# A change to a kernel

A Trainium2 kernel in raw Bass. Each change is traced through the code before it is run; then its result is given, and at the end why.

## The inputs

From the reference program:

~~~python
kernel_name = 'mk_prb_d2_jaxref_r8_c2f5c0'
~~~

The reference program's inputs, by name, type and shape:

~~~text
L0_attn_x: float32 [4, 512, 256]
L0_attn_wq: float32 [256, 256]
L0_attn_bq: float32 [256]
L0_attn_wk: float32 [256, 256]
L0_attn_bk: float32 [256]
L0_attn_wv: float32 [256, 256]
L0_attn_bv: float32 [256]
L0_attn_wo: float32 [256, 256]
L0_attn_bo: float32 [256]
L0_ffn_router_weight: float32 [32, 256]
L0_ffn_e_bias: float32 [32]
L0_ffn_Wg: float32 [32, 176, 256]
L0_ffn_Wu: float32 [32, 176, 256]
L0_ffn_Wd: float32 [32, 256, 176]
L0_ffn_sWg: float32 [352, 256]
L0_ffn_sWu: float32 [352, 256]
L0_ffn_sWd: float32 [256, 352]
L1_attn_Wq: float32 [16, 256]
L1_attn_Wk: float32 [16, 256]
L1_attn_Wog: float32 [256, 256]
L1_attn_Wig: float32 [256, 256]
L1_attn_g_weight: float32 [256]
L1_ffn_gate_weight: float32 [8, 256]
L1_ffn_gate_w: float32 [8, 176, 256]
L1_ffn_up_w: float32 [8, 176, 256]
L1_ffn_down_w: float32 [8, 256, 176]
L1_ffn_sh_gate_w: float32 [352, 256]
L1_ffn_sh_up_w: float32 [352, 256]
L1_ffn_sh_down_w: float32 [256, 352]
~~~

## The kernel

This version passes the check below. Parts that the changes do not touch are left out, as marked.

~~~python
from contextlib import ExitStack
import numpy as np
import concourse.bass as bass
from concourse import mybir
F32 = mybir.dt.float32
F32R = mybir.dt.float32r
ALU = mybir.AluOpType
ACT = mybir.ActivationFunctionType
AX_X = mybir.AxisListType.X
P = 128
D = 256
KD = D // P
BATCH, SEQ = 4, 512
T = BATCH * SEQ
BLK = 512
NBLK = T // BLK
NT = T // P
HEAD = 16
LN_EPS = 1e-5
E0, G0, F0 = 32, 8, 176
TOPG0, TOPK0, SCALE0 = 4, 8, 2.5
E1, G1, F1 = 8, 4, 176
TOPG1, TOPK1 = 2, 2
SHARED = 2 * F0
TILES0 = -(-(E0 * F0 + SHARED) // P)
TILES1 = -(-(E1 * F1 + SHARED) // P)
KC0, KC1 = 2 * E0 + 1, 2 * E1 + 1
CH = 32
NCH = SEQ // CH
GLA_SCALE = float(HEAD) ** -0.5
C_ID, C_HEADS, C_CAUSAL, C_START, C_TRI = 0, P, 2 * P, 3 * P, 3 * P + SEQ
C_ALL = C_TRI + G0 * G0 + G1 * G1 + E1 * E1 + 2
C_EPS, C_TINY = C_ALL - 2, C_ALL - 1
C_HSEL = C_ALL
C_ALL += 2 * (D // HEAD)
TINY = 1e-8
V_BQ, V_BO, V_GW, V_ROUTE0 = 0, 2, 4, 6
V_ROUTE1 = V_ROUTE0 + KD * P
V_ALL = V_ROUTE1 + KD * P
KV_RING = 4
KV_LAG = 3
QUARTERS = 4
TOKENS_AT = 0
STD_AT = TOKENS_AT + QUARTERS
WIDTH_AT = STD_AT + 1
LOGITS_AT = WIDTH_AT + QUARTERS
ROUTE_AT = LOGITS_AT + 1
COMB_AT = ROUTE_AT + 6
# ... lines 49 to 55 stand in the diff
R_BKV, R_EB = 0, 2 * D
R_ALL = R_EB + E0
class Phase:
    def __init__(self, layer, half, first):
        self.layer, self.half, self.first = layer, half, first
        self.tiles = (TILES0, TILES1)[layer]
        self.kc = (KC0, KC1)[layer]
        self.pairs = (self.tiles - 1) // 2
        self.rest = self.tiles - 2 * self.pairs
        self.peel = {0: 1, 1: HALF_DONE // 4 + 1}.get(2 * layer + half, self.pairs)
        self.last = first + self.tiles
PHASES = []
for _layer in range(2):
    for _half in range(2):
        PHASES.append(Phase(_layer, _half, PHASES[-1].last if PHASES else 0))
ALL_TILES = PHASES[-1].last
FIRST_ASIDE = (2 * PHASES[1].first, 2 * PHASES[2].first)
def aside(ph, u):
    half = int(ph.layer == 1)
    return half, u - FIRST_ASIDE[half]
def needed(n):
    return not isinstance(n, int) or n > 0
def build(nc, x_t, x_nat, w_attn, vecs, rows, consts, w_gla, moe0, moe1, expand0, expand1, out_t):
    with ExitStack() as ctx:
        def sb(name, shape, dt=F32):
            return ctx.enter_context(nc.sbuf_tensor(name, shape, dt))
        def sem(name):
            return ctx.enter_context(nc.semaphore(name))
        def f(ap):
            return ap.bitcast(F32)
        banks = ctx.enter_context(nc.psum_tensor("banks", [P, 8, BLK], F32))
        bank = [banks[:, i, :] for i in range(8)]
        x = sb("x", [P, KD, T])
        xn = sb("xn", [P, KD, T])
        xn_hi = sb("xn_hi", [P, KD, T], F32R)
        xn_lo = sb("xn_lo", [P, KD, T], F32R)
        square = sb("square", [P, 2, KD, BLK])
        std = sb("std", [P, 2, BLK])
        x_tok = x[:].rearrange("p k (c j d) -> p (k c) j d", c=2, d=D)
        turned = square[:].rearrange("p a k n -> p (a k n)").rearrange("p (q j d) -> p q j d", j=2, d=D)
        bn = sb("bn", [P, NT, 6])
        mean_var = sb("mean_var", [P, NT, 2])
        rstd = sb("rstd", [P, NT])
        cst = sb("cst", [P, C_ALL])
        vec = sb("vec", [P, V_ALL])
        row = sb("row", [P, R_ALL])
        mean_w = sb("mean_w", [P, P])
        ones = sb("ones", [P, P])
        a_hi = sb("a_hi", [P, KD, 2, BLK], F32R)
        a_lo = sb("a_lo", [P, KD, 2, BLK], F32R)
        wo_hi = sb("wo_hi", [P, KD, D], F32R)
        wo_lo = sb("wo_lo", [P, KD, D], F32R)
        w_raw = sb("w_raw", [P, 2, 3 * D])
        w_gu_hi = sb("w_gu_hi", [P, 2, 2 * D], F32R)
        w_gu_lo = sb("w_gu_lo", [P, 2, 2 * D], F32R)
        w_dn_hi = sb("w_dn_hi", [P, 2, D], F32R)
        w_dn_lo = sb("w_dn_lo", [P, 2, D], F32R)
        e_raw = sb("e_raw", [P, 2, P])
        e_sel = sb("e_sel", [P, 2, P], F32R)
        zero = sb("zero", [P, P], F32R)
        gate = sb("gate", [P, 2, BLK])
        h_hi = sb("h_hi", [P, 2, BLK], F32R)
        h_lo = sb("h_lo", [P, 2, BLK], F32R)
        q_exp = gate
        state_hi, state_lo = (h[:].rearrange("p a n -> p (a n)")[:, 0:2 * SW].rearrange("p (h n) -> p h n", h=2)
                              for h in (h_hi, h_lo))
        a_nat = std[:].rearrange("p u (r n) -> p u r n", r=2)
        score = sb("score", [P, NT, E0])
        pick = sb("pick", [P, NT, E0])
        rep = sb("rep", [P, NT, E0])
        pair = [std[:, n, :].rearrange("p (j t g a) -> p j t g a", j=2, t=NT, g=G0) for n in range(2)]
        group = sb("group", [P, NT, G0])
        compare = [square[:, n].rearrange("p k n -> p (k n)") for n in range(2)]
        rank = sb("rank", [P, NT, G0])
        top = sb("top", [P, NT, 8])
        tot = sb("tot", [P, NT, 1])
        comb = sb("comb", [P, NT, KC0])
# ... lines 133 to 149 left out
        kq_hi = sb("kq_hi", [P, KD, 2, BATCH, P], F32R)
        kq_lo = sb("kq_lo", [P, KD, 2, BATCH, P], F32R)
        og_hi = sb("og_hi", [P, KD, 2 * D], F32R)
        og_lo = sb("og_lo", [P, KD, 2 * D], F32R)
        rec_q = sb("rec_q", [P, SEQ])
        rec_k = sb("rec_k", [P, SEQ])
        run = sb("run", [P, SEQ])
        q_bd = sb("q_bd", [P, NCH, BATCH, CH])
        k_bd = sb("k_bd", [P, NCH, BATCH, CH])
        e_bd = sb("e_bd", [P, NCH, BATCH, CH])
        x_chunk = sb("x_chunk", [P, 2, KD, BATCH, CH])
# ... lines 161 to 163 left out
        s_st = row[:, 0:2 * D].rearrange("p (j n) -> p j n", j=2)
# ... lines 165 to 205 left out
        state_clear = sem("state_clear")
# ... lines 207 to 226 left out
        gla_ready = sem("gla_ready")
        tokens_out = sem("tokens_out")
        softmax_exp = sem("softmax_exp")
        decays_done = sem("decays_done")
        rms_used = sem("rms_used")
        chunk_in = sem("chunk_in")
# ... lines 233 to 254 left out
        pool_chain = sem("pool_chain")
        block = ctx.enter_context(nc.Block())
        def blk(c):
            return slice(c * BLK, (c + 1) * BLK)
        @block.sync
        def _(sp):
# ... lines 261 to 273 left out
            def load_tile(ph, n, m):
                src, sel = ((moe0, expand0), (moe1, expand1))[ph.layer]
                sp.dma_start(w_raw[:, n % 2, :], src[m]).then_inc(raw_in[n % 2], 16)
                sp.dma_start(e_raw[0:ph.kc, n % 2, :], sel[m]).then_inc(raw_in[n % 2], 16)
            for ph in PHASES:
                if ph.layer == 1 and ph.half == 0:
                    sp.wait_ge(attn_done, BATCH)
# ... lines 281 to 287 left out
                with sp.Fori(0, (ph.tiles - 2) // 2) as i:
                    for j in range(2):
# ... lines 290 to 292 left out
                        src, sel = ((moe0, expand0), (moe1, expand1))[ph.layer]
                        b = n % 2
                        sp.dma_start(w_raw[:, b, :], src[bass.ds(2 * i + (2 + j), 1), :, :]
# ... lines 296 to 302 left out
                    load_tile(ph, n, ph.tiles - 1)
            for half in range(2):
                for a in range(4):
                    kd, c = a // 2, 2 * half + a % 2
                    sp.wait_ge(acc_read, 8 + 4 * half + a + 1)
                    if half == 0:
                        sp.wait_ge(y_added, c + 1)
                    sp.dma_start(out_t[:, kd, blk(c)], x[:, kd, blk(c)]).then_inc(stored, 16)
            sp.wait_ge(stored, 16 * 8)
        @block.gpsimd
        def _(pool):
            nc.gpsimd.memset(mean_w[:], 1.0 / D)
            nc.gpsimd.memset(ones[:], 1.0)
            nc.gpsimd.memset(state[:], 0.0).then_inc(const_made, 1)
            nc.gpsimd.memset(f(kv_hi[:, :, 2 * D:2 * D + 2]), 1.0).then_inc(const_made, 1)
            nc.gpsimd.memset(f(kv_lo[:, :, 2 * D:2 * D + 2]), 0.0).then_inc(const_made, 1)
            nc.gpsimd.memset(f(zero[:]), 0.0).then_inc(const_made, 1)
            pool.wait_ge(small_in, 16)
            parts = ((w0_hi[:, :, D:3 * D], w0_lo[:, :, D:3 * D], w0_raw[:, :, D:3 * D]),
                     (w0_hi[:, :, 0:D], w0_lo[:, :, 0:D], w0_raw[:, :, 0:D]),
                     (wo_hi[:], wo_lo[:], w0_raw[:, :, 3 * D:4 * D]))
            for n, (hi, lo, raw) in enumerate(parts):
                nc.gpsimd.tensor_copy(hi, raw).then_inc(small_hi_done, 1)
                pool.wait_ge(small_hi_done, n + 1)
                nc.gpsimd.tensor_tensor(lo, raw, f(hi), ALU.subtract).then_inc(small_lo_done, 1)
            def kv_low(t):
                pool.wait_ge(kv_hi_done, t + 1)
                if t >= KV_RING:
                    pool.wait_ge(state_mm, t - KV_RING + 1)
                nc.gpsimd.tensor_tensor(kv_lo[:, t % KV_RING, 0:2 * D], kv[:, t % KV_RING, :],
                                        f(kv_hi[:, t % KV_RING, 0:2 * D]), ALU.subtract).then_inc(kv_lo_done, 1)
            def q_low(b):
                for m in range(2):
                    pool.wait_ge(q_hi_done, 2 * b + m + 1)
                    if b >= 1:
                        pool.wait_ge(ratio_mm, 2 * b)
                    nc.gpsimd.tensor_tensor(q_lo[:, m, :], qf[:, m, :], f(q_hi[:, m, :]),
                                            ALU.subtract).then_inc(q_lo_done, 1)
            for t in range(NT + 2):
                if t < NT:
                    kv_low(t)
                if t % 4 == 1 and t >= 4:
                    q_low(t // 4 - 1)
            def norm_parts(half):
                for q in range(QUARTERS):
                    n = NBLK + QUARTERS * half + q + 1
                    cols = slice((8 * half + 2 * q) * P, (8 * half + 2 * q + 2) * P)
                    pool.wait_ge(normed, n)
                    nc.gpsimd.tensor_copy(xn_hi[:, :, cols], xn[:, :, cols]).then_inc(norm_hi, 1)
                    pool.wait_ge(norm_hi, n)
                    nc.gpsimd.tensor_tensor(xn_lo[:, :, cols], xn[:, :, cols], f(xn_hi[:, :, cols]),
                                            ALU.subtract).then_inc(norm_lo, 1)
            pool.wait_ge(attn_done, BATCH)
            for z in (q_bd[:], k_bd[:], e_bd[:], f(kq_hi[:]), f(kq_lo[:])):
                last = nc.gpsimd.memset(z, 0.0)
            last.then_inc(pool_chain, 1)
            norm_parts(0)
            pool.wait_ge(small_in, 32)
            nc.gpsimd.tensor_copy(og_hi[:], w1_raw[:, :, 2 * HEAD:]).then_inc(pool_chain, 1)
            pool.wait_ge(pool_chain, 2)
            raw = w1_raw[:, :, 0:2 * HEAD].rearrange("p k (w h) -> p k w h", w=2)
            for b in range(BATCH):
                own = (slice(None), slice(None), slice(None), b, slice(32 * b, 32 * b + HEAD))
                nc.gpsimd.tensor_copy(kq_hi[own], raw).then_inc(pool_chain, 1)
            nc.gpsimd.tensor_tensor(og_lo[:], w1_raw[:, :, 2 * HEAD:], f(og_hi[:]), ALU.subtract)\
                .then_inc(small_lo_done, 1)
            pool.wait_ge(pool_chain, 2 + BATCH)
            for b in range(BATCH):
                own = (slice(None), slice(None), slice(None), b, slice(32 * b, 32 * b + HEAD))
                nc.gpsimd.tensor_tensor(kq_lo[own], raw, f(kq_hi[own]), ALU.subtract).then_inc(small_lo_done, 1)
            norm_parts(1)
            def chunk_values(i):
                if i >= 2:
                    pool.wait_ge(v_tp, i - 1)
                nc.gpsimd.tensor_copy(x_chunk[:, i % 2],
                                      xn[:].rearrange("p k (b c s) -> p c k b s", b=BATCH, s=CH)[:, i])\
                    .then_inc(chunk_in, 1)
# ... lines 380 to 397 stand in the diff
                if c < NBLK:
                    pool.wait_ge(o_hi_done, c + 1)
                    if c >= 2:
                        pool.wait_ge(go_mm, 2 * (c - 1))
                    nc.gpsimd.tensor_tensor(a_lo[:, :, c % 2, :], xn[:, :, blk(c)], f(a_hi[:, :, c % 2, :]),
                                            ALU.subtract).then_inc(o_lo_done, 1)
                if c >= 1:
                    pool.wait_ge(y_done, c)
                    nc.gpsimd.tensor_tensor(x[:, :, blk(c - 1)], x[:, :, blk(c - 1)], xn[:, :, blk(c - 1)],
                                            ALU.add).then_inc(y_added, 1)
        @block.tensor
        def _(pe):
            def three(out, w, wsl, m, msl, start, stop):
                (wh, wl), (mh, ml) = w, m
                pe.matmul(out, wh[wsl], mh[msl], start=start, stop=False, skip_group_check=True)
                pe.matmul(out, wh[wsl], ml[msl], start=False, stop=False, skip_group_check=True)
                return pe.matmul(out, wl[wsl], mh[msl], start=False, stop=stop, skip_group_check=True)
            XN = (xn_hi, xn_lo)
            W0, WO = (w0_hi, w0_lo), (wo_hi, wo_lo)
            KQ, OG = (kq_hi, kq_lo), (og_hi, og_lo)
            everything = slice(None)
            def to_width(c):
                pe.wait_ge(nat_normed, c + 1)
                if c >= 2:
                    pe.wait_ge(normed, c - 1)
                for k in range(KD):
                    for j in range(4):
                        mm = pe.transpose(bank[4 + 2 * (c % 2) + k][:, j * P:(j + 1) * P],
                                          x_tok[:, c, j, k * P:(k + 1) * P], cst[:, C_ID:C_ID + P])
                mm.then_inc(norm_tp, 1)
            def logits(tiles, to, n_e, v0):
                for t in tiles:
                    at = t % 8 * n_e
                    for k in range(KD):
                        mm = pe.matmul(to[:, at:at + P], xn[:, k, t * P:(t + 1) * P],
                                       vec[:, v0 + k * P:v0 + (k + 1) * P], start=k == 0, stop=k == 1)
                mm.then_inc(logits_done, 1)
            def logits0(c):
                pe.wait_ge(normed, c + 1)
                logits(range(4 * c, 4 * c + 4), bank[2 + c // 2], E0, V_ROUTE0)
            def combine_turn(c, kc, to):
                for j in range(4):
                    mm = pe.transpose(to[0:kc, j * P:(j + 1) * P], comb[:, 4 * c + j, 0:kc], cst[:, C_ID:C_ID + P])
                mm.then_inc(comb_tp, 1)
            pe.wait_ge(const_in, 48)
            for c in range(NBLK):
                to_width(c)
                if c >= 1:
                    logits0(c - 1)
            logits0(NBLK - 1)
            pe.wait_ge(small_lo_done, 1)
            def kv_product(t):
                pe.wait_ge(norm_lo, t // 4 + 1)
                if t >= 2:
                    pe.wait_ge(kv_biased, t - 1)
                for k in range(KD):
                    mm = three(bank[t % 2][:], XN, (everything, k, slice(t * P, t * P + P)),
                               W0, (everything, k, slice(D, 3 * D)), k == 0, k == 1)
                mm.then_inc(kv_mm, 1)
            def query_product(b):
                for m in range(2):
                    u = 2 * b + m
                    if b >= 1:
                        pe.wait_ge(q_biased, u - 1)
                    if b >= 2:
                        pe.wait_ge(attn_done, b - 1)
                    for k in range(KD):
                        mm = three(bank[2 + m][:], W0, (everything, k, slice(m * P, m * P + P)),
                                   XN, (everything, k, blk(b)), k == 0, k == 1)
                    mm.then_inc(q_mm, 1)
            def state_product(t):
                b, j, r = t // 4, t % 4, t % KV_RING
                pe.wait_ge(kv_lo_done, t + 1)
                if t == 0:
                    pe.wait_ge(normed, NBLK)
                if j == 0 and b >= 1:
                    pe.wait_ge(state_masked, 2 * b)
                for hb in range(2):
                    mm = three(bank[4 + hb][:, 0:D + 2], (kv_hi, kv_lo), (everything, r, slice(hb * P, hb * P + P)),
                               (kv_hi, kv_lo), (everything, r, slice(D, 2 * D + 2)), j == 0, j == 3)
                mm.then_inc(state_mm, 1)
            def ratio_product(u):
# ... lines 480 to 483 left out
                for r in range(2):
                    toks = slice(((2 * u + r) % 4) * P, ((2 * u + r) % 4 + 1) * P)
# ... lines 486 to 489 left out
            def attn_turn(b):
                pe.wait_ge(attn_nat, 2 * b + 2)
                pe.wait_ge(q_biased, min(2 * b + 4, 2 * BATCH))
# ... lines 493 to 498 left out
            for t in range(NT + 6):
# ... lines 500 to 506 left out
                if j == 0 and 1 <= b <= BATCH:
                    if b == 1:
                        pe.wait_ge(score_done, 1)
                        pe.wait_ge(small_lo_done, 2)
                    query_product(b - 1)
                if j == 1 and b >= 2:
                    attn_turn(b - 2)
                if j == 2 and b == BATCH:
                    pe.wait_ge(kv_biased, NT)
                    pe.wait_ge(comb_done, 1)
                    for c in range(NBLK):
                        if c >= 2:
                            pe.wait_ge(comb_t_done, c - 1)
                        combine_turn(c, KC0, bank[c % 2])
                if j == 3 and b >= 1:
                    ratio_product(2 * (b - 1))
            side = bank[3]
            def turn_tokens(half, q):
                if q == 0:
                    pe.wait_ge(acc_read, 4 * (half + 1))
                    if half == 1:
                        pe.wait_ge(comb_t_done, NBLK + 2)
                else:
                    pe.wait_ge(tokens_out, QUARTERS * half + q)
                for j in range(2):
                    t = 8 * half + 2 * q + j
                    for k in range(KD):
                        mm = pe.transpose(side[:, j * D + k * P:j * D + (k + 1) * P],
                                          x[:, k, t * P:(t + 1) * P], cst[:, C_ID:C_ID + P])
                mm.then_inc(token_tp, 1)
            def turn_width(half, q):
                n = NBLK + QUARTERS * half + q
                pe.wait_ge(nat_normed, n + 1)
                if q == 0:
                    pe.wait_ge(tokens_out, QUARTERS * (half + 1))
                else:
                    pe.wait_ge(normed, n)
                for k in range(KD):
                    for j in range(2):
                        mm = pe.transpose(side[:, (2 * k + j) * P:(2 * k + j + 1) * P],
                                          turned[:, q, j, k * P:(k + 1) * P], cst[:, C_ID:C_ID + P])
                mm.then_inc(norm_tp, 1)
            def recurrence_product(w):
                pe.wait_ge(norm_lo, NBLK + 2 * QUARTERS)
                pe.wait_ge(small_lo_done, 4 + BATCH)
                if w == 0:
                    pe.wait_ge(score_done, 3)
                else:
                    pe.wait_ge(gla_act, 1)
                for b in range(BATCH):
                    for k in range(KD):
                        mm = three(side[:], KQ, (everything, k, w, b, everything),
                                   XN, (everything, k, blk(b)), b == 0 and k == 0, b == 3 and k == 1)
                mm.then_inc(gla_kq_mm, 1)
            def combine1(half, s):
                c = 2 * half + s
                pe.wait_ge(comb_done, 2 + half)
                if s == 1:
                    pe.wait_ge(comb_t_done, NBLK + c)
                elif half == 1:
                    pe.wait_ge(gla_act, 2)
                combine_turn(c, KC1, side)
            def chunk_front(i):
                pe.wait_ge(chunk_in, i + 1)
                if i == 0:
                    pe.wait_ge(gla_ready, 1)
                    pe.wait_ge(comb_t_done, 2 * NBLK)
                else:
                    pe.wait_ge(o_done, i)
                    pe.wait_ge(s_done, i)
                for k in range(KD):
                    pe.transpose(side[:, k * P:(k + 1) * P], x_chunk[:, i % 2, k].rearrange("p b s -> p (b s)"),
                                 cst[:, C_ID:C_ID + P])
                pe.transpose(side[:, D:D + P], e_bd[:, i].rearrange("p b s -> p (b s)"),
                             cst[:, C_ID:C_ID + P]).then_inc(v_tp, 1)
                pe.matmul(side[:, D + P:D + 2 * P], k_bd[:, i].rearrange("p b s -> p (b s)"),
                          q_bd[:, i].rearrange("p b s -> p (b s)"), start=True, stop=True).then_inc(sc_mm, 1)
            def chunk_back(i):
                pe.wait_ge(v_done, i + 1)
                pe.wait_ge(sc_done, i + 1)
                pe.matmul(side[:, 0:D], ke[:, i % 2, :], v_nat[:, i % 2, :], start=True, stop=True,
                          skip_group_check=True).then_inc(upd_mm, 1)
                for m in range(KD):
                    o = side[:, D + m * P:D + (m + 1) * P]
                    pe.matmul(o, v_nat[:, i % 2, m * P:(m + 1) * P], sc[:, i % 2, :], start=True, stop=False,
                              skip_group_check=True)
                    mm = pe.matmul(o, s_st[:, i % 2, m * P:(m + 1) * P],
                                   q_bd[:, i].rearrange("p b s -> p (b s)"), start=False, stop=True,
                                   skip_group_check=True)
                mm.then_inc(o_mm, 1)
            def mean_square(c):
                pe.wait_ge(osq_done, c + 1)
                if c == 0:
                    pe.wait_ge(s_done, NCH)
                for t in range(4 * c, 4 * c + 4):
                    j = t % 4
                    for k in range(KD):
                        mm = pe.matmul(side[:, t:t + P], square[:, c % 2, k, j * P:(j + 1) * P],
                                       mean_w[:], start=k == 0, stop=k == 1)
                mm.then_inc(ms_mm, 1)
            def spread(c):
                pe.wait_ge(diag_done, c + 1)
                if c == 0:
                    pe.wait_ge(rms_std, 1)
                else:
                    pe.wait_ge(go_silu, 2 * c)
                pe.matmul(side[:], ones[:], std[:, c % 2, :], start=True, stop=True).then_inc(spread_mm, 1)
            def gate_product(c, m):
                pe.wait_ge(o_lo_done, c + 1)
                if m == 0:
                    pe.wait_ge(rms_used, c + 1)
                else:
                    pe.wait_ge(go_silu, 2 * c + 1)
                for k in range(KD):
                    three(side[:], OG, (everything, k, slice(D + m * P, D + m * P + P)),
                          XN, (everything, k, blk(c)), k == 0, False)
                for k in range(KD):
                    mm = three(side[:], OG, (everything, k, slice(m * P, m * P + P)),
                               (a_hi, a_lo), (everything, k, c % 2, everything), False, k == 1)
                mm.then_inc(go_mm, 1)
            def step(half, n):
                if n < STD_AT:
                    turn_tokens(half, n - TOKENS_AT)
                elif WIDTH_AT <= n < LOGITS_AT:
                    turn_width(half, n - WIDTH_AT)
                elif n == LOGITS_AT:
                    pe.wait_ge(normed, NBLK + QUARTERS * (half + 1))
                    logits(range(8 * half, 8 * half + 8), side, E1, V_ROUTE1)
                elif COMB_AT <= n < HALF_DONE:
                    combine1(half, n - COMB_AT)
                elif half == 1 and KQ_AT <= n < KQ_AT + 2:
                    recurrence_product(n - KQ_AT)
                elif half == 1 and CHUNKS_AT <= n < MEAN_AT:
                    chunk_front(n - CHUNKS_AT)
                elif half == 1 and MEAN_AT <= n < OUT_AT:
                    mean_square(n - MEAN_AT)
                elif half == 1 and OUT_AT <= n < OUT_AT + 3 * NBLK:
                    c, part = (n - OUT_AT) // 3, (n - OUT_AT) % 3
                    if part == 0:
                        spread(c)
                    else:
                        gate_product(c, part - 1)
            def step_end(half, n):
                if half == 1 and CHUNKS_AT <= n < MEAN_AT:
                    chunk_back(n - CHUNKS_AT)
            def unit_front(ph, i, tb, ub, beside=False):
                par, s, u, tile = tb % 2, ub % 2, 4 * i + ub, 2 * i + tb
                toks = blk(2 * ph.half + s)
                pe.wait_ge(gu_lo_done, tile + 1)
                if needed(u):
                    pe.wait_ge(weighted, u)
                pe.matmul(bank[2][:], e_sel[0:ph.kc, par, :], comb_t[0:ph.kc, toks],
                          start=True, stop=True).then_inc(cw_mm, 1)
                if needed(u):
                    pe.wait_ge(silu_done, u)
                for k in range(KD):
                    mm = three(bank[0][:], (w_gu_hi, w_gu_lo), (everything, par, slice(k * P, k * P + P)),
                               XN, (everything, k, toks), k == 0, k == 1)
                mm.then_inc(gate_mm, 1)
                if beside:
# ... lines 667 to 669 left out
                for k in range(KD):
                    mm = three(bank[1][:], (w_gu_hi, w_gu_lo), (everything, par, slice(D + k * P, D + k * P + P)),
                               XN, (everything, k, toks), k == 0, k == 1)
                mm.then_inc(up_mm, 1)
            def unit_down(ph, i, tb, ub, last=False):
# ... lines 675 to 677 left out
                for m in range(KD):
                    mm = three(bank[4 + 2 * m + s][:], (w_dn_hi, w_dn_lo), (everything, par, slice(m * P, m * P + P)),
# ... lines 680 to 706 left out
            def begin0(half):
                def go():
                    pe.wait_ge(small_lo_done, 3)
                    pe.wait_ge(attn_lo_done, 2 * half + 2)
                    for m in range(KD):
                        for s in range(2):
                            if half == 1:
                                pe.wait_ge(acc_read, 2 * m + s + 1)
                            for k in range(KD):
                                three(bank[4 + 2 * m + s][:], WO, (everything, k, slice(m * P, m * P + P)),
# ... lines 717 to 728 left out
            pe.wait_ge(attn_nat, 2 * BATCH)
# ... lines 730 to 736 left out
        def _(act):
# ... lines 738 to 793 left out
            for t in range(NT + 6):
# ... lines 795 to 802 left out
                if j == 0 and 1 <= b <= BATCH:
                    queries_elu(b - 1)
                if j == 1 and 1 <= b <= BATCH:
# ... lines 806 to 808 left out
                if j == 2 and b == BATCH:
                    for c in range(NBLK):
                        comb_copy(c, c, KC0, bank[c % 2])
            act.wait_ge(attn_done, BATCH)
# ... lines 813 to 821 left out
            def o_out(i):
                act.wait_ge(o_mm, i + 1)
                act.wait_ge(s_done, i + 1)
                for m in range(KD):
                    cp = nc.scalar.copy(
                        xn[:, m, :].rearrange("p (b c s) -> p c b s", b=BATCH, s=CH)[:, i],
                        side[:, D + m * P:D + (m + 1) * P].rearrange("p (b s) -> p b s", b=BATCH))
                cp.then_inc(o_done, 1)
# ... lines 830 to 838 left out
            def step(half, n):
                eps = cst[:, C_EPS:C_EPS + 1]
                tiles = slice(8 * half, 8 * half + 8)
# ... lines 842 to 854 left out
                elif n == ROUTE_AT:
                    if half == 1:
                        act.wait_ge(gla_kq_mm, 1)
                        nc.scalar.activation(rec_q[:], side[:], ACT.Silu).then_inc(gla_act, 1)
# ... lines 859 to 864 left out
                elif half == 1 and n == KQ_AT + 1:
                    act.wait_ge(gla_kq_mm, 2)
                    nc.scalar.activation(rec_k[:], side[:], ACT.Sigmoid).then_inc(gla_act, 1)
                    act.wait_ge(gla_act, 2)
                    nc.scalar.activation(std[:, 0, :], rec_k[:], ACT.Sigmoid, scale=-1.0).then_inc(gla_act, 1)
                elif half == 1 and CHUNKS_AT <= n < MEAN_AT:
                    chunk_act(n - CHUNKS_AT)
# ... lines 872 to 880 left out
            def step_end(half, n):
                if half == 0:
                    return
                if CHUNKS_AT <= n < MEAN_AT:
                    o_out(n - CHUNKS_AT)
# ... lines 886 to 945 left out
        def _(dve):
# ... lines 947 to 1041 left out
            def route0(t):
# ... lines 1043 to 1059 left out
                elif t == 10:
                    combine_parts(slice(0, NT), rep[:], E0)
# ... lines 1062 to 1109 left out
                    dve.wait_ge(q_biased, 2 * b + m + 1)
                    v.scalar_tensor_tensor(out=qf[:, m, :], in0=q_exp[:, m, :], scalar=1.0,
                                           in1=qf[:, m, :], op0=ALU.min, op1=ALU.add).then_inc(q_full, 1)
            for t in range(NT + 6):
                b, j = t // 4, t % 4
                if j == 3 and b >= 1:
                    for hb in range(2):
                        state_low(2 * (b - 1) + hb)
                if j == 0 and b >= 2:
                    ratio(2 * (b - 2))
                if t < NT:
                    kv_bias_min(t)
                if 1 <= t <= NT:
                    kv_elu(t - 1)
                if j == 0 and b >= 2:
                    ratio(2 * (b - 2) + 1)
                if j == 1 and 1 <= b <= BATCH:
                    queries_elu(b - 1)
                if j == 2 and b >= 1:
                    for hb in range(2):
                        mask_state(2 * (b - 1) + hb)
                route0(t)
            for c in range(2):
                attn_low(c)
            side = bank[3]
            def route1(half, n):
                nt = NT // 2
                tiles = slice(nt * half, nt * half + nt)
                w8, ex, total = score[:, tiles, 0:E1], pick[:, tiles, 0:E1], tot[:, tiles]
                two = ex.rearrange("p t (g e) -> p t g e", g=G1)
                gr, masked, sel = group[:, tiles, 0:G1], rep[:, tiles, 0:E1], rep[:, tiles, E1:2 * E1]
                t1 = C_TRI + G0 * G0
                group_order = (gr, nt, G1, cst[:, t1:t1 + G1 * G1])
                expert_order = (masked, nt, E1, cst[:, t1 + G1 * G1:t1 + G1 * G1 + E1 * E1])
                if n == LOGITS_AT:
                    dve.wait_ge(logits_done, NBLK + half + 1)
                    link(v.tensor_copy(w8, side[:, 0:nt * E1].rearrange("p (t e) -> p t e", e=E1)))
                    link(v.tensor_reduce(total[:, :, 0], w8, AX_X, ALU.max))
                    v.tensor_tensor(w8, w8, total.to_broadcast([P, nt, E1]), ALU.subtract).then_inc(score_done, 1)
                elif n == ROUTE_AT:
                    dve.wait_ge(softmax_exp, half + 1)
                    link(v.tensor_reduce(total[:, :, 0], ex, AX_X, ALU.add))
                    link(v.reciprocal(total, total))
                    link(v.tensor_tensor(ex, ex, total.to_broadcast([P, nt, E1]), ALU.mult))
                    link(v.tensor_tensor(gr, two[:, :, :, 0], two[:, :, :, 1], ALU.max))
                elif n == ROUTE_AT + 1:
                    rank_compare(*group_order)
                    rank_ties(*group_order)
                elif n == ROUTE_AT + 2:
                    rank_count(nt, G1, TOPG1, gr)
                    link(v.tensor_tensor(masked.rearrange("p t (g e) -> p t g e", g=G1), two,
                                         gr.unsqueeze(3).to_broadcast([P, nt, G1, E1 // G1]), ALU.mult))
                elif n == ROUTE_AT + 3:
                    rank_compare(*expert_order)
                elif n == ROUTE_AT + 4:
                    rank_ties(*expert_order)
                elif n == ROUTE_AT + 5:
                    rank_count(nt, E1, TOPK1, sel)
                    link(v.tensor_tensor(masked, masked, sel, ALU.mult))
                    combine_parts(tiles, masked, E1)
            def decays(part):
                decay, first = std[:, 0, :], std[:, 1, :]
                starts = cst[:, C_START:C_START + SEQ]
                h = SEQ // 2
                if part == 0:
                    dve.wait_ge(gla_act, 3)
                    link(v.tensor_tensor(first, decay, starts, ALU.mult))
                    link(v.tensor_tensor(decay, decay, first, ALU.subtract))
                    link(v.tensor_tensor_scan(run[:], decay, first, 0.0, ALU.mult, ALU.add))
                elif part == 1:
                    link(v.reciprocal(first[:, 0:h], run[:, 0:h]))
                elif part == 2:
                    link(v.reciprocal(first[:, h:SEQ], run[:, h:SEQ]))
                elif part == 3:
                    v.scalar_tensor_tensor(out=rec_q[:], in0=rec_q[:], scalar=GLA_SCALE, in1=run[:],
                                           op0=ALU.mult, op1=ALU.mult)
                    link(v.tensor_tensor(rec_k[:], rec_k[:], first, ALU.mult))
                    ends = run[:].rearrange("p (c s) -> p c s", s=CH)[:, :, CH - 1:CH]
# ... lines 1188 to 1193 stand in the diff
                if i >= 2:
                    dve.wait_ge(o_mm, i - 1)
                v.tensor_tensor(sc[:, i % 2, :], side[:, D + P:D + 2 * P], cst[:, C_CAUSAL:C_CAUSAL + P],
                                ALU.mult).then_inc(sc_done, 1)
            def chunk_state(i):
# ... lines 1199 to 1205 stand in the diff
                                       scalar=run[:, (i + 1) * CH - 1:(i + 1) * CH], in1=side[:, 0:D],
                                       op0=ALU.mult, op1=ALU.add).then_inc(s_done, 1)
            def diagonal(c):
                if c >= 2:
                    dve.wait_ge(spread_mm, c - 1)
                for j in range(4):
                    last = v.tensor_scalar(std[:, c % 2, j * P:(j + 1) * P], cst[:, C_ID:C_ID + P],
                                           rstd[:, 4 * c + j:4 * c + j + 1], None, ALU.mult)
                last.then_inc(diag_done, 1)
            def output(c, part):
                if part == 0:
                    dve.wait_ge(spread_mm, c + 1)
                    dve.wait_ge(o_lo_done, c + 1)
                    v.tensor_tensor(xn[:, :, blk(c)], xn[:, :, blk(c)], over_width(side), ALU.mult)\
                        .then_inc(rms_used, 1)
                    return
                m = part - 1
                dve.wait_ge(rms_used, c + 1)
                dve.wait_ge(go_silu, 2 * c + m + 1)
                last = v.scalar_tensor_tensor(out=xn[:, m, blk(c)], in0=xn[:, m, blk(c)],
                                              scalar=vec[:, V_GW + m:V_GW + m + 1], in1=og_gate[:, m, :],
                                              op0=ALU.mult, op1=ALU.mult)
                if m == 1:
                    last.then_inc(y_done, 1)
            def step(half, n):
                if half == 1 and CHUNKS_AT <= n < MEAN_AT:
                    chunk_scores(n - CHUNKS_AT)
            def step_end(half, n):
                if n < STD_AT:
                    t = 8 * half + 2 * n
                    dve.wait_ge(tokens_out, QUARTERS * half + n + 1)
                    last = stats(range(t, t + 2), lambda j: turned[:, n, j, :])
                    if n == STD_AT - 1:
                        last.then_inc(var_done, 1)
                if STD_AT <= n < STD_AT + 2:
                    if n == STD_AT:
                        dve.wait_ge(std_done, NBLK + half + 1)
                        own = rstd[:, 8 * half:8 * half + 8]
                        link(v.reciprocal(own, own))
                    for q in range(2 * (n - STD_AT), 2 * (n - STD_AT) + 2):
                        t = 8 * half + 2 * q
                        normalise(range(t, t + 2), lambda j: turned[:, q, j, :])
# ... lines 1248 to 1254 stand in the diff
                if n == OUT_AT - 1:
                    dve.wait_ge(rms_std, 1)
                    link(v.reciprocal(rstd[:], rstd[:]))
                    diagonal(0)
                    diagonal(1)
                if OUT_AT <= n < OUT_AT + 3 * NBLK:
                    output((n - OUT_AT) // 3, (n - OUT_AT) % 3)
                for c, at in ((2, OUT_AT + 1), (3, OUT_AT + 4)):
                    if n == at:
                        diagonal(c)
            def split_gu(i, tb):
                par = tb % 2
                dve.wait_ge(gu_hi_done, 4 * i + (2 * tb + 2))
                if needed(4 * i + 2 * tb - 2):
                    dve.wait_ge(up_mm, 4 * i + (2 * tb - 2))
                v.tensor_tensor(w_gu_lo[:, par, :], w_raw[:, par, 0:2 * D], f(w_gu_hi[:, par, :]),
                                ALU.subtract).then_inc(gu_lo_done, 1)
            def split_dn(i, tb):
                par = tb % 2
                dve.wait_ge(dn_hi_done, 2 * i + (tb + 1))
                if needed(4 * i + 2 * tb - 2):
                    dve.wait_ge(down_mm, 4 * i + (2 * tb - 2))
                v.tensor_tensor(w_dn_lo[:, par, :], w_raw[:, par, 2 * D:3 * D], f(w_dn_hi[:, par, :]),
                                ALU.subtract).then_inc(dn_lo_done, 1)
            def unit(split, i, tb, ub, ph=None):
                s = ub % 2
                dve.wait_ge(silu_done, 4 * i + (ub + 1))
                dve.wait_ge(cw_mm, 4 * i + (ub + 1))
                v.tensor_tensor(gate[:, s, :], gate[:, s, :], bank[2][:], ALU.mult).then_inc(weighted, 1)
                if ph is not None:
                    step(*aside(ph, ub))
                dve.wait_ge(up_mm, 4 * i + (ub + 1))
                dve.wait_ge(weighted, 4 * i + (ub + 1))
                v.tensor_tensor(gate[:, s, :], gate[:, s, :], bank[1][:], ALU.mult).then_inc(hid_done, 1)
                if split:
                    if s == 0:
                        split_gu(i, tb + 1)
                    else:
                        split_dn(i, tb + 1)
                dve.wait_ge(h_hi_done, 4 * i + (ub + 1))
                if needed(4 * i + ub - 1):
                    dve.wait_ge(down_mm, 4 * i + (ub - 1))
                v.tensor_tensor(h_lo[:, s, :], gate[:, s, :], f(h_hi[:, s, :]), ALU.subtract).then_inc(h_lo_done, 1)
                if ph is not None:
                    step_end(*aside(ph, ub))
            def experts(ph):
                t0 = ph.first
                def two_tiles(i, tb, ub, beside=None):
                    for j in range(4):
                        unit(True, i, tb + j // 2, ub + j, beside)
                for i in range(ph.peel):
                    two_tiles(0, t0 + 2 * i, 2 * t0 + 4 * i, ph if ph is not PHASES[0] else None)
                if ph.peel < ph.pairs:
                    with dve.Fori(ph.peel, ph.pairs) as i:
                        two_tiles(i, t0, 2 * t0)
                for u in range(2 * (t0 + 2 * ph.pairs), 2 * ph.last):
                    unit(u // 2 + 1 < ALL_TILES, 0, u // 2, u, ph if ph.layer == 1 else None)
                dve.wait_ge(down_mm, 2 * ph.last)
                if ph is PHASES[0]:
                    dve.wait_ge(x_t_in, 16)
                if ph is PHASES[3]:
                    dve.wait_ge(y_added, NBLK)
                for a in range(4):
                    kd, c = a // 2, 2 * ph.half + a % 2
                    if ph.layer == 0:
                        v.scalar_tensor_tensor(out=x[:, kd, blk(c)], in0=bank[4 + a][:],
                                               scalar=vec[:, V_BO + kd:V_BO + kd + 1], in1=x[:, kd, blk(c)],
                                               op0=ALU.add, op1=ALU.add).then_inc(acc_read, 1)
                    else:
                        v.tensor_tensor(x[:, kd, blk(c)], bank[4 + a][:], x[:, kd, blk(c)],
                                        ALU.add).then_inc(acc_read, 1)
            split_gu(0, 0)
            split_dn(0, 0)
            experts(PHASES[0])
            for c in range(2, 4):
                attn_low(c)
            experts(PHASES[1])
            experts(PHASES[2])
            experts(PHASES[3])
def _constants():
# ... lines 1335 to 1338 left out
    same = p[:, None] // CH == p[None] // CH
    c[:, C_CAUSAL:C_CAUSAL + P] = same & (p[:, None] <= p[None])
    c[:, C_START:C_START + SEQ] = np.arange(SEQ) % CH == 0
# ... lines 1342 to 1372 left out
def kernel(**inputs):
# ... lines 1374 to 1406 left out
    return np.ascontiguousarray(got.transpose(1, 0, 2).reshape(D, T).T).reshape(BATCH, SEQ, D)
~~~

## The check

Each version is built for the chip and then run in the instruction-level simulator with its race detector on. The run must end, and the outputs must be finite and agree with the reference within bounds. A version can fail by a data race, a semaphore race, a deadlock, NaN or inf, wrong values, a read of memory that it has not written, or a refusal by the build. The simulator fills memory that was never written with NaN and refuses most reads of bytes that still belong to an earlier tile. The race detector takes semaphore waits and drains, with what follows from them, as order. Queue order serves between TensorE's matmuls and transposes, except in the row-tile case below; on another engine it does not order a compute instruction's write after an earlier compute instruction's read, whatever the distance. It also counts as data races, when nothing orders them, two engines on one PSUM bank and 32-partition quadrant, reads included; two matmuls from different row tiles of one tiling mode into one bank and quadrant; and two Pool instructions in which different Q7 cores both read or both write the same 16 partitions, the cores being counted from each operand's start partition. A wait on an engine's compute instruction covers its earlier compute instructions. Most reads of SBUF or PSUM bytes last written under another tensor's name are refused, padding included.

## Change 1, to the kernel above

~~~diff
--- before.py
+++ after.py
@@ -49,7 +49,7 @@
 HALF_DONE = COMB_AT + 2
 KQ_AT = ROUTE_AT
 DECAY_AT = COMB_AT
-CHUNKS_AT = DECAY_AT + 5
+CHUNKS_AT = DECAY_AT + 6
 MEAN_AT = CHUNKS_AT + SEQ // 32
 OUT_AT = MEAN_AT + NBLK
 SW = D + D // HEAD
@@ -380,18 +380,7 @@
             chunk_values(0)
             chunk_values(1)
             pool.wait_ge(decays_done, 1)
-            nc.gpsimd.memset(s_st[:, 0, :], 0.0).then_inc(pool_chain, 1)
-            for b in range(BATCH):
-                r = slice(32 * b, 32 * b + 32)
-                pool.wait_ge(pool_chain, 3 + BATCH + b)
-                if b == 0:
-                    pool.wait_ge(chunk_in, 2)
-                for dst, src in ((q_bd, rec_q[:]), (k_bd, rec_k[:]), (e_bd, std[:, 0, :])):
-                    cp = nc.gpsimd.tensor_copy(dst[r, :, b, :], src[r, :].rearrange("p (c s) -> p c s", s=CH))
-                if b + 1 < BATCH:
-                    cp.then_inc(pool_chain, 1)
-            cp.then_inc(gla_ready, 1)
-            pool.wait_ge(gla_ready, 1)
+            nc.gpsimd.memset(s_st[:, 0, :], 0.0).then_inc(state_clear, 1)
             for i in range(2, NCH):
                 chunk_values(i)
             for c in range(NBLK + 1):
@@ -1188,6 +1177,15 @@
                     v.tensor_tensor(decay.rearrange("p (c s) -> p c s", s=CH),
                                     rec_k[:].rearrange("p (c s) -> p c s", s=CH),
                                     ends.to_broadcast([P, NCH, CH]), ALU.mult).then_inc(decays_done, 1)
+                else:
+                    dve.wait_ge(decays_done, 1)
+                    dve.wait_ge(pool_chain, 1)
+                    for b in range(2 * (part - 4), 2 * (part - 4) + 2):
+                        r = slice(32 * b, 32 * b + 32)
+                        for dst, src in ((q_bd, rec_q[:]), (k_bd, rec_k[:]), (e_bd, decay)):
+                            cp = v.tensor_copy(dst[r, :, b, :], src[r, :].rearrange("p (c s) -> p c s", s=CH))
+                    if part == 5:
+                        cp.then_inc(gla_ready, 1)
             def chunk_scores(i):
                 dve.wait_ge(sc_mm, i + 1)
                 dve.wait_ge(v_done, i + 1)
@@ -1199,7 +1197,7 @@
                 dve.wait_ge(upd_mm, i + 1)
                 dve.wait_ge(o_mm, i + 1)
                 if i == 0:
-                    dve.wait_ge(gla_ready, 1)
+                    dve.wait_ge(state_clear, 1)
                 else:
                     dve.wait_ge(s_done, i)
                 v.scalar_tensor_tensor(out=s_st[:, (i + 1) % 2, :], in0=s_st[:, i % 2, :],
@@ -1248,7 +1246,7 @@
                 route1(half, n)
                 if half == 0:
                     return
-                if DECAY_AT <= n < DECAY_AT + 4:
+                if DECAY_AT <= n < DECAY_AT + 6:
                     decays(n - DECAY_AT)
                 if CHUNKS_AT <= n < MEAN_AT:
                     chunk_state(n - CHUNKS_AT)
~~~

### Trace

1. The diff, hunk by hunk.
   - Hunk 1: `CHUNKS_AT` goes from `DECAY_AT + 5` to `DECAY_AT + 6`, which shifts `MEAN_AT` and `OUT_AT`.
   - Hunk 2 (Pool): the memset of `s_st[:, 0, :]` now increments `state_clear`. The copies into `q_bd`, `k_bd`, `e_bd`, the `pool_chain` waits, the `chunk_in` wait and the `gla_ready` increment and wait are gone.
   - Hunk 3 (Vector): `decays` gains parts 4 and 5, which make those copies and increment `gla_ready`.
   - Hunk 4 (Vector): `chunk_state(0)` waits on `state_clear` instead of `gla_ready`.
   - Hunk 5 (Vector): `decays` runs for six steps.

2. Hunk 1, numbers. STD_AT = 4, WIDTH_AT = 5, LOGITS_AT = 9, ROUTE_AT = 10, COMB_AT = 16, DECAY_AT = 16. CHUNKS_AT goes 21 -> 22, MEAN_AT 37 -> 38, OUT_AT 41 -> 42. The last output step is OUT_AT + 11 = 53. Are there enough units? TILES1 = ceil((8*176 + 352)/128) = ceil(13.75) = 14, so phases 2 and 3 hold 28 units each. `aside` then gives n = 0..55. For these phases `peel` equals `pairs` = 6, and the two tail tiles also pass `ph` since `ph.layer == 1`. Step 53 is reached, with two to spare. The engines share the constants, so their steps shift together.

3. Does the shift move a write to `x` across a phase end? Phase 2's accumulator reads come after n = 27. The first `y_done` comes at n = 44, from Vector after those reads, and Pool's add into `x` waits `y_done`. Phase 3's reads wait `dve.wait_ge(y_added, NBLK)`. That closes it.

4. Hunks 3 and 5, data. At n = 19 part 3 writes `rec_q`, `rec_k` and `decay`, the last with `decays_done`. At n = 20 part 4 waits `decays_done` >= 1, which covers the earlier Vector writes. The Trainium skill's VectorE page says the DRAIN after each op does not make a same-engine read after write safe, and names a semaphore as one cure. Part 4 copies b = 0, 1 and part 5 copies b = 2, 3. Slices are 0:32, 32:64, 64:96, 96:128, with source and destination on the same partitions. Each copy has one fp32 SBUF input and an SBUF output of [32, 16, 32], so the operands are legal and the shapes agree. All four b are covered.

5. Is the zero fill ordered before the copies? Pool memsets `q_bd`, `k_bd`, `e_bd`, `kq_hi`, `kq_lo`, and `last.then_inc(pool_chain, 1)` sits on the fifth. Vector's `dve.wait_ge(pool_chain, 1)` covers all five. The next increment is the `og_hi` copy, later in the same Pool stream, so reaching 1 means the memsets. The remaining Pool waits are 2 and 2 + BATCH = 6, met by 1 + 1 + 4 increments. Removing the old 7, 8, 9, 10 targets with their increments leaves none dangling.

6. Vector's copies read `std[:, 0, :]`, and `diagonal(0)` later writes it. Queue order does not order a write after a read there. The last copy increments `gla_ready`, `chunk_front(0)` waits it on TensorE, and Vector later waits `sc_mm`, incremented after that. The chain orders the reads before n = 41. The same `gla_ready` wait covers TensorE's reads of `e_bd`, `k_bd`, `q_bd`. Closed.

7. Deadlock? Pool waits `decays_done` >= 1 (Vector, n = 19), then clears the state and goes to `chunk_values(2)`, which waits `v_tp` >= 1 from `chunk_front(0)`. That needs `chunk_in` >= 1, already given, and `gla_ready` from Vector at n = 21. No cycle appears. The dropped `pool.wait_ge(chunk_in, 2)` guarded only the removed Pool copies against neighbours. The other rewrite of `x_chunk` slot 0 has its `v_tp` wait.

8. Hunks 2 and 4: who reads `s_st[:, 0, :]` first? Vector reads it in `chunk_state(0)`, after `dve.wait_ge(state_clear, 1)`, so that read is ordered. TensorE reads it earlier, in `chunk_back(0)`: `pe.matmul(o, s_st[:, i % 2, m * P:(m + 1) * P], ...)` with i = 0. Indeed `chunk_state(0)` itself waits `o_mm` >= 1, the increment of that very matmul. So the wait on `state_clear` comes after the TensorE read and cannot protect it.

9. Does another wait give TensorE the order?
   - `chunk_in` >= 1: from `chunk_values(0)`, issued on Pool before the memset. Even value 2 is before it.
   - `gla_ready` >= 1: formerly from a Pool copy behind the memset, now from Vector part 5. Vector has by then waited only `decays_done` (its own) and `pool_chain` >= 1, at the phase-start memsets, among the new waits.
   - `comb_t_done` >= 8: combine transposes for routing, ready without the state.
   - `sc_done` >= 1: `chunk_scores(0)` waits `sc_mm` and `v_done`, neither from Pool's memset.
   - `v_done` >= 1: its producer in `chunk_act` is left out.

10. Could the omitted lines carry the edge? Pool's stream after the memset increments only `state_clear`, `chunk_in` 3 and up, `o_lo_done` and `y_added`. `chunk_in` 3 needs `v_tp` >= 1. The passing version has no printed increment of `state_clear`, and Pool's stream is printed whole, so an omitted wait on it would have needed another incrementer. No printed line supplies the order. The later Pool values belong to chunk 2 onward: TensorE first waits `chunk_in` >= 3 in `chunk_front(2)`, after the read in `chunk_back(0)`.

11. What else follows for `s_st`? It is a view of `row[:, 0:2 * D]`, the same tensor name, so the bytes need not be NaN. In simulated time the memset starts after n = 19 and the matmul runs at n = 22, so the value is probably zero in practice. The race detector takes only waits and drains, with what follows from them, so timing does not help. Slot 1 is written by Vector with `s_done` and read in `chunk_back(1)` after `pe.wait_ge(s_done, i)` in the front, so only the slot 0 clear is exposed.

12. Weighing. The moved copies, the step budget, the `pool_chain` wait and the reuse of `std` all close. The old `gla_ready` carried two facts, that the block-diagonal tiles were ready and that the state was cleared. The second now goes to Vector alone. Pool's memset of `s_st[:, 0, :]` and TensorE's read in `chunk_back(0)` are unordered on every schedule by the printed waits. The forecast is a data race, with the only doubt being an unseen edge through `chunk_act`.

Verdict before the run: it fails with a data race (chance of passing: 5 in 100).

### Result

The version failed with a data race.

~~~text
RaceCondition: Single-core race (core 0)
READ(row) without proper synchronization with prior op WRITE(row) which is Pool instruction #75, but this READ is only synchronized with Pool instructions through #73.
Prior Instruction I-421 :  PL Memset wait:S[decays_done]>=1 out=[dt.float32@row_set:[[544, 128], [1, 256]]] mode=Const constant=0  update:S[state_clear]++1
Current Instruction I-2817 :  PE Matmult out=[dt.float32@banks_set+1792:[[4096, 128], [1, 128]]] in=[dt.float32@q_bd_set:[[2048, 128], [1, 128]], dt.float32@row_set:[[544, 128], [1, 128]]] start_tensor_calc=False stop_tensor_calc=True tile_size=(128, 128) tile_position=(0, 0) 
~~~

## Trying a fix

Step 8 found it. Pool #75 (I-421) is the memset of `s_st[:, 0, :]`; I-2817 is the `chunk_back(0)` matmul reading `row`. #73 fits `chunk_values(0)`, two Pool instructions earlier, reached through `chunk_in`. TensorE itself needs `state_clear`; `gla_ready` may stay Vector's.

~~~diff
--- before.py
+++ after.py
@@ -574,4 +574,6 @@
                 pe.wait_ge(v_done, i + 1)
                 pe.wait_ge(sc_done, i + 1)
+                if i == 0:
+                    pe.wait_ge(state_clear, 1)
                 pe.matmul(side[:, 0:D], ke[:, i % 2, :], v_nat[:, i % 2, :], start=True, stop=True,
                           skip_group_check=True).then_inc(upd_mm, 1)
~~~

The wait puts the clear before both state matmuls of `chunk_back(0)`. Pool reaches the memset after `decays_done`, without needing anything from `chunk_back(0)`, so no cycle forms. Later slot 0 writes follow `o_mm`. The moved Vector copies keep their waits. The remaining risk is a left-out Scalar line that relied on Pool's old `gla_ready`; the wait also covers `chunk_values(1)`, so a pass is likely. Chance of passing: 93 in 100.

The patched version passed the check.

The run confirms the edge in the simulator, with no second fault behind it; the patched version was not run on a chip. The patch cures the fault and keeps the whole change. The matmuls of `chunk_back(0)` that do not read `s_st` wait too. The wait could stand just before the `s_st` matmul, or in Vector's part 5 before `gla_ready`; neither was run.

## Why change 1 failed

The deciding rule is the check's: only waits and drains, with what follows from them, order two engines. Before the change, TensorE's `pe.wait_ge(gla_ready, 1)` protected the read, because Pool raised `gla_ready` behind the memset. The Trainium skill's architecture page calls unsynchronised access to the same memory a real hazard. A chip could read the old `row` contents if Pool ran late; not run.

The trace in hindsight. The forecast of the trace was right, and steps 8 and 9 decided it. Steps 9 and 12 left open an edge through the left-out `chunk_act`; the message settles that there is none. Step 11's "probably zero in practice" is a timing guess that no run on a chip shows. The patched version, which keeps the moved copies, the new step count and the `pool_chain` wait, supports the closures in steps 2 to 7 under the check.

To carry over. When a semaphore's increment moves from one engine to another, list every earlier instruction of the old engine that the increment covered, and find, for each later access on another engine that conflicts with it, a wait that still orders the two, directly or through other waits. The first reader of the leftover work must wait on its new semaphore or on something else that proves that work complete, such as a later compute instruction of the same engine; here that reader is TensorE's matmul, and the wait before Vector's later update comes too late for it.
